# Rescheduling of the second and third cross-layer pieces and the MLP across batches on the scalar, vector and tensor engines

A Trainium2 kernel in raw Bass, reviewed for correctness before it was run.

## The reference

~~~python
import numpy as np
import jax
import jax.numpy as jnp
def _softmax(x, axis=-1):
    return jax.nn.softmax(x, axis=axis)
def _gelu(x):
    return jax.nn.gelu(x, approximate=True)
def _silu(x):
    return jax.nn.silu(x)
def _sigmoid(x):
    return jax.nn.sigmoid(x)
def _layernorm(x, axis=-1, eps=1e-05):
    m = jnp.mean(x, axis=axis, keepdims=True)
    v = jnp.var(x, axis=axis, keepdims=True)
    return (x - m) / jnp.sqrt(v + eps)
def _scatter_add(tgt, idx, src, axis=0):
    return tgt.at[idx].add(src)
def _segment_sum(src, seg, n):
    return jax.ops.segment_sum(src, seg, n)
kernel_name = 'mk_dlrm_tower_d1_rec_r8_be876a'
def setup_inputs(seed: int=0):
    np.random.seed(seed)
    _w = jnp.asarray
    def _rec_inputs():
        import jax
        import jax.numpy as jnp
        _tk = jax.random.key(seed)
        dense_ctx = jax.random.normal(jax.random.fold_in(_tk, 190), (2048, 16), jnp.float32)
        ids = jnp.stack([jax.random.randint(jax.random.fold_in(_tk, 200 + f), (2048,), 0, v, jnp.int32) for f, v in enumerate([1000, 1250, 1000, 12500, 1000, 1250, 1250, 12500, 1000, 12500, 12500, 12500, 1250, 1250, 12500, 1250])], axis=1)
        tbl_0 = 0.05 * jax.random.normal(jax.random.fold_in(_tk, 500 + 0), (1000, 256), jnp.float32)
        tbl_1 = 0.05 * jax.random.normal(jax.random.fold_in(_tk, 500 + 1), (1250, 256), jnp.float32)
        tbl_2 = 0.05 * jax.random.normal(jax.random.fold_in(_tk, 500 + 2), (1000, 256), jnp.float32)
        tbl_3 = 0.05 * jax.random.normal(jax.random.fold_in(_tk, 500 + 3), (12500, 256), jnp.float32)
        tbl_4 = 0.05 * jax.random.normal(jax.random.fold_in(_tk, 500 + 4), (1000, 256), jnp.float32)
        tbl_5 = 0.05 * jax.random.normal(jax.random.fold_in(_tk, 500 + 5), (1250, 256), jnp.float32)
        tbl_6 = 0.05 * jax.random.normal(jax.random.fold_in(_tk, 500 + 6), (1250, 256), jnp.float32)
        tbl_7 = 0.05 * jax.random.normal(jax.random.fold_in(_tk, 500 + 7), (12500, 256), jnp.float32)
        tbl_8 = 0.05 * jax.random.normal(jax.random.fold_in(_tk, 500 + 8), (1000, 256), jnp.float32)
        tbl_9 = 0.05 * jax.random.normal(jax.random.fold_in(_tk, 500 + 9), (12500, 256), jnp.float32)
        tbl_10 = 0.05 * jax.random.normal(jax.random.fold_in(_tk, 500 + 10), (12500, 256), jnp.float32)
        tbl_11 = 0.05 * jax.random.normal(jax.random.fold_in(_tk, 500 + 11), (12500, 256), jnp.float32)
        tbl_12 = 0.05 * jax.random.normal(jax.random.fold_in(_tk, 500 + 12), (1250, 256), jnp.float32)
        tbl_13 = 0.05 * jax.random.normal(jax.random.fold_in(_tk, 500 + 13), (1250, 256), jnp.float32)
        tbl_14 = 0.05 * jax.random.normal(jax.random.fold_in(_tk, 500 + 14), (12500, 256), jnp.float32)
        tbl_15 = 0.05 * jax.random.normal(jax.random.fold_in(_tk, 500 + 15), (1250, 256), jnp.float32)
        _rk = jax.random.fold_in(_tk, 7)
        W_top1 = 0.125 * jax.random.normal(jax.random.fold_in(_tk, 801), (64, 512), jnp.float32)
        W_top2 = 0.0441942 * jax.random.normal(jax.random.fold_in(_tk, 802), (512, 256), jnp.float32)
        W_top3 = 0.0625 * jax.random.normal(jax.random.fold_in(_tk, 803), (256, 1), jnp.float32)
        b_top1 = jnp.zeros((512,), jnp.float32)
        b_top2 = jnp.zeros((256,), jnp.float32)
        return (dense_ctx, ids, tbl_0, tbl_1, tbl_2, tbl_3, tbl_4, tbl_5, tbl_6, tbl_7, tbl_8, tbl_9, tbl_10, tbl_11, tbl_12, tbl_13, tbl_14, tbl_15, W_top1, b_top1, W_top2, b_top2, W_top3)
    dense_ctx, ids, tbl_0, tbl_1, tbl_2, tbl_3, tbl_4, tbl_5, tbl_6, tbl_7, tbl_8, tbl_9, tbl_10, tbl_11, tbl_12, tbl_13, tbl_14, tbl_15, W_top1, b_top1, W_top2, b_top2, W_top3 = _rec_inputs()
    def _L0_rec_setup():
        import jax, jax.numpy as jnp
        import numpy as np
        B, F, E = (512, 16, 256)
        N_LAYERS = 3
        key = jax.random.key(seed)
        k1, k2, k3 = jax.random.split(key, 3)
        x = jax.random.normal(k1, (B, F, E), dtype=jnp.float32)
        Ws = jax.random.normal(k2, (N_LAYERS, F, F * F), dtype=jnp.float32) * 0.05
        bs = jax.random.normal(k3, (N_LAYERS, F), dtype=jnp.float32) * 0.05
        return {'x': x, 'Ws': Ws, 'bs': bs}
    _L0_rec_all = _L0_rec_setup()
    _L0_rec_in = {k: v for k, v in _L0_rec_all.items() if k in ('Ws', 'bs')}
    del _L0_rec_all
    return {'dense_ctx': dense_ctx, 'ids': ids, 'tbl_0': tbl_0, 'tbl_1': tbl_1, 'tbl_2': tbl_2, 'tbl_3': tbl_3, 'tbl_4': tbl_4, 'tbl_5': tbl_5, 'tbl_6': tbl_6, 'tbl_7': tbl_7, 'tbl_8': tbl_8, 'tbl_9': tbl_9, 'tbl_10': tbl_10, 'tbl_11': tbl_11, 'tbl_12': tbl_12, 'tbl_13': tbl_13, 'tbl_14': tbl_14, 'tbl_15': tbl_15, 'W_top1': W_top1, 'b_top1': b_top1, 'W_top2': W_top2, 'b_top2': b_top2, 'W_top3': W_top3, 'L0_rec_Ws': _L0_rec_in['Ws'], 'L0_rec_bs': _L0_rec_in['bs']}
def reference(dense_ctx, ids, tbl_0, tbl_1, tbl_2, tbl_3, tbl_4, tbl_5, tbl_6, tbl_7, tbl_8, tbl_9, tbl_10, tbl_11, tbl_12, tbl_13, tbl_14, tbl_15, W_top1, b_top1, W_top2, b_top2, W_top3, L0_rec_Ws, L0_rec_bs):
    import jax
    import jax.numpy as jnp
    def _L0_rec_ref(x, Ws, bs):
        import jax, jax.numpy as jnp
        import numpy as np
        B, F, E = (512, 16, 256)
        N_LAYERS = 3
        B_, F_, E_ = x.shape
        n_layers = Ws.shape[0]
        xk = x
        outs = []
        for i in range(n_layers):
            z = jnp.einsum('bfe,bge->bfge', x, xk).reshape(B_, F_ * F_, E_)
            z = jnp.swapaxes(z, 1, 2)
            z = jnp.einsum('bcl,oc->bol', z, Ws[i]) + bs[i][None, :, None]
            z = jax.nn.relu(z)
            z = jnp.sum(z, axis=-1)
            outs.append(z)
            xk = jnp.broadcast_to(z[:, :, None], (B_, F_, E_))
        return jnp.concatenate(outs, axis=1)
    e = jnp.stack([tbl_0[ids[:, 0]], tbl_1[ids[:, 1]], tbl_2[ids[:, 2]], tbl_3[ids[:, 3]], tbl_4[ids[:, 4]], tbl_5[ids[:, 5]], tbl_6[ids[:, 6]], tbl_7[ids[:, 7]], tbl_8[ids[:, 8]], tbl_9[ids[:, 9]], tbl_10[ids[:, 10]], tbl_11[ids[:, 11]], tbl_12[ids[:, 12]], tbl_13[ids[:, 13]], tbl_14[ids[:, 14]], tbl_15[ids[:, 15]]], axis=1)
    z = _L0_rec_ref(e, L0_rec_Ws, L0_rec_bs)
    z = z.reshape(z.shape[0], -1)
    h = jnp.concatenate([z, dense_ctx], axis=1)
    h = jnp.maximum(h @ W_top1 + b_top1, 0.0)
    h = jnp.maximum(h @ W_top2 + b_top2, 0.0)
    y = h @ W_top3
    return y
_drawn_inputs = setup_inputs
def setup_inputs(seed=0):
    import zlib
    import numpy as np
    out = dict(_drawn_inputs(seed))
    spreads = {'b_top1': (0.0, 2.0), 'b_top2': (0.0, 2.0)}
    factors = {'dense_ctx': 8.0}
    for name, (base, spread) in spreads.items():
        noise = np.random.default_rng([zlib.crc32(name.encode()), seed]).standard_normal(out[name].shape)
        drawn = base * np.exp(spread * noise) if base else spread * noise
        out[name] = jnp.asarray(drawn.astype(out[name].dtype))
    for name, factor in factors.items():
        out[name] = (out[name] * factor).astype(out[name].dtype)
    return out
~~~

## The kernel before

This version passed the check below.

~~~python
from contextlib import ExitStack
import numpy as np
import concourse.bass as bass
from concourse import mybir
F32 = mybir.dt.float32
BF16 = mybir.dt.bfloat16
I32 = mybir.dt.int32
U32 = mybir.dt.uint32
ALU = mybir.AluOpType
ACT = mybir.ActivationFunctionType
P = 128
NF = 16
E = 256
HALVES = E // P
NL = 3
GROUPS = 4
GR = P // GROUPS
NSETS = NF // 2 + 1
SET = NF * P
DVE_SETS = 6
NDVE = 2 * DVE_SETS - 1
NPOOL = 4
PROD_RING = 3
ORDER = (0, 7, 1, 8, 2, 3, 4, 5, 6)
ADDER = (0, 1, 2, 0, 3, 1, 2, 3, 0)
NGRP = (NSETS + 1) // 2
BANK = 512
TQ = 4
XPOSE_AT = (0, 3, 4, 5)
TF = NF * HALVES // TQ
PIECES = 2
PO = NF // PIECES
NTT = 2 * PIECES
NACC = 2 * NF
JUNK = 4
def build(nc, tables, ids, w0t, w12t, bias0, bias12, dense, w1, b1, w2, b2, w3,
          identity, sel_out, y_out):
    NB = ids.shape[1] // NF
    TURNS = NB // 2
    H1, H2 = w1.shape[1], w2.shape[1]
    M1, M2 = H1 // P, H2 // P
    MB = M1 + M2
    ND = dense.shape[2]
    KH = NL * NF + ND
    MC = 2 * P
    with ExitStack() as ctx:
        def sb(name, shape, dt=F32):
            return ctx.enter_context(nc.sbuf_tensor(name, shape, dt))
        def ps(name, shape):
            return ctx.enter_context(nc.psum_tensor(name, shape, F32))
        def sem(name):
            return ctx.enter_context(nc.semaphore(name))
        x_rows = sb("x_rows", [P, 2, NF, E])
        xt = sb("xt", [P, 2, HALVES, NF, P])
        sq = sb("sq", [P, HALVES, NF, P])
        prod = sb("prod", [P, PROD_RING, HALVES, NF, P])
        prod7 = sb("prod7", [P, HALVES, NF, P])
        prod8 = sb("prod8", [P, HALVES, NF // 2, P])
        relu0 = sb("relu0", [P, 2, 2 * BANK])
        zs_sb = sb("zs_sb", [P, BANK])
        yt_sb = sb("yt_sb", [P, BANK])
        y_sb = sb("y_sb", [P, 2, 2, NF, NF])
        outer = sb("outer", [P, PIECES, PO, NF, NF])
        junk = sb("junk", [P, JUNK, NF * NF], BF16)
        z_cur = sb("z_cur", [P, 2, NL, NF])
        dense_sb = sb("dense_sb", [P, NB, ND])
        cat = sb("cat", [P, 2, P])
        feat = sb("feat", [KH, MC])
        h1 = sb("h1", [P, M1, MC])
        h2 = sb("h2", [P, M2, MC])
        y_row = sb("y_row", [1, MC])
        ids_sb = sb("ids_sb", [P, NB * NF], I32)
        ids_cur = sb("ids_cur", [P, 2, NF], U32)
        w0_sb = sb("w0_sb", [P, HALVES, GR])
        w12_sb = sb("w12_sb", [P, HALVES, 2 * NF])
        bias0_sb = sb("bias0_sb", [P, 1])
        bias12_sb = sb("bias12_sb", [P, 2, NF])
        ident = sb("ident", [P, P])
        sel = sb("sel", [P, 2, GR])
        w1_sb = sb("w1_sb", [KH, H1])
        b1_sb = sb("b1_sb", [P, M1])
        w2_sb = sb("w2_sb", [P, M1, H2])
        b2_sb = sb("b2_sb", [P, M2])
        w3_sb = sb("w3_sb", [P, M2])
        z_ps = ps("z_ps", [P, 2, 2 * BANK])
        t_ps = ps("t_ps", [P, TF, P])
        zs_ps = ps("zs_ps", [P, BANK])
        turn_ps = ps("turn_ps", [P, BANK])
        setup_loaded = sem("setup_loaded")
        zeroed = sem("zeroed")
        ids_loaded = sem("ids_loaded")
        mlp_loaded = sem("mlp_loaded")
        ids_copied = sem("ids_copied")
        gathered = [[sem(f"gathered{par}{half}") for half in range(2)] for par in range(2)]
        batches_free = sem("batches_free")
        xpose_ready = sem("xpose_ready")
        xpose_moved = sem("xpose_moved")
        first_squared = sem("first_squared")
        dve_prod = sem("dve_prod")
        pool_prod = sem("pool_prod")
        set_done = sem("set_done")
        relu_done = sem("relu_done")
        pairs_summed = sem("pairs_summed")
        zs_moved = sem("zs_moved")
        z0_ready = sem("z0_ready")
        z0_moved = sem("z0_moved")
        yt_ready = sem("yt_ready")
        yt_moved = sem("yt_moved")
        y_ready = sem("y_ready")
        y_moved = sem("y_moved")
        outer_done = sem("outer_done")
        acc_done = sem("acc_done")
        z_stored = sem("z_stored")
        feat_ps_ready = sem("feat_ps_ready")
        feat_ready = sem("feat_ready")
        h_ready = sem("h_ready")
        h_done = sem("h_done")
        out_ready = sem("out_ready")
        out_copied = sem("out_copied")
        stored = sem("stored")
        SETUP_LOADS = 5 + GROUPS
        MLP_LOADS = 6
        GATHER = 16 * NF // 2
        block = ctx.enter_context(nc.Block())
        def mlp_ps(m):
            if m < M1:
                return t_ps[:, 2 * m:2 * m + 2, :].rearrange("p i s -> p (i s)")
            return turn_ps[:, (m - M1) * MC:(m - M1 + 1) * MC]
        def first_ps(q):
            return t_ps[:, :, :] if q in (0, 3) else z_ps[:, q - 1, :].rearrange("p (f s) -> p f s", f=TF)
        def done_sets(b, d):
            return NSETS * b + ORDER.index(d) + 1
        def columns(step):
            return BANK // 2 if ORDER[step] == NF // 2 else BANK
        @block.sync
        def _(sp):
            sp.dma_start(ids_sb[:, :], ids).then_inc(ids_loaded, 16)
            sp.dma_start(ident[:, :], identity).then_inc(setup_loaded, 16)
            sp.dma_start(w12_sb[:, :, :], w12t.rearrange("(h p) o -> p h o", p=P)).then_inc(setup_loaded, 16)
            sp.dma_start(sel[:, :, :], sel_out).then_inc(setup_loaded, 16)
            sp.dma_start(bias12_sb[:, :, :].rearrange("p l o -> p (l o)"),
                         bias12.to_broadcast([P, 2 * NF])).then_inc(setup_loaded, 16)
            sp.wait_ge(zeroed, 2)
            sp.dma_start(w0_sb[:, :, 0:NF], w0t.rearrange("(h p) o -> p h o", p=P)).then_inc(setup_loaded, 16)
            for j in range(GROUPS):
                sp.dma_start(bias0_sb[j * GR:j * GR + NF, :], bias0).then_inc(setup_loaded, 16)
            sp.dma_start(dense_sb[:, :, :], dense).then_inc(mlp_loaded, 16)
            sp.dma_start(w1_sb[:, :], w1).then_inc(mlp_loaded, 16)
            sp.dma_start(b1_sb[:, :], b1).then_inc(mlp_loaded, 16)
            sp.dma_start(w2_sb[:, :, :], w2.rearrange("(m p) n -> p m n", p=P)).then_inc(mlp_loaded, 16)
            sp.dma_start(b2_sb[:, :], b2).then_inc(mlp_loaded, 16)
            sp.dma_start(w3_sb[:, :], w3).then_inc(mlp_loaded, 16)
            with sp.Fori(0, TURNS) as turn:
                sp.wait_ge(out_copied, turn + 1)
                sp.dma_start(y_out[:, bass.ds(MC * turn, MC)], y_row[:, :]).then_inc(stored, 16)
            sp.wait_ge(stored, 16 * TURNS)
        @block.gpsimd
        def _(pool):
            def products_wrap(b, par, first):
                d = DVE_SETS
                pool.wait_ge(set_done, done_sets(b, d - PROD_RING))
                pool.tensor_tensor(prod[:, (d - 1) % PROD_RING, :, NF - d:NF, :], xt[:, par, :, NF - d:NF, :],
                                   xt[:, par, :, 0:d, :], ALU.mult).then_inc(pool_prod, 1)
            def gather(b, turn, par, first, wrap=None):
                if not first:
                    pool.wait_ge(gathered[par][0], GATHER * turn)
                    pool.wait_ge(gathered[par][1], GATHER * turn)
                pool.tensor_copy(ids_cur[:, par, :], ids_sb[:, bass.ds(NF * b, NF)]).then_inc(ids_copied, 1)
                if not first:
                    pool.wait_ge(xpose_ready, TQ * (b - 1))
                pool.wait_ge(ids_copied, b + 1)
                pool.sem_inc(batches_free, 1)
                for f in range(NF):
                    pool.indirect_dma_start(
                        out=x_rows[:, par, f, :], out_offset=None, in_=tables[f],
                        in_offset=bass.IndirectOffsetOnAxis(ap=ids_cur[:, par, f:f + 1], axis=0),
                    ).then_inc(gathered[par][f // (NF // 2)], 16)
                if wrap is not None:
                    products_wrap(*wrap)
            def products(b, par, first):
                pool.wait_ge(xpose_moved, TQ * (2 * b + 1))
                if not first:
                    pool.wait_ge(set_done, done_sets(b - 1, 7))
                d = 7
                pool.tensor_tensor(prod7[:, :, 0:NF - d, :], xt[:, par, :, 0:NF - d, :],
                                   xt[:, par, :, d:NF, :], ALU.mult).then_inc(pool_prod, 1)
                pool.tensor_tensor(prod7[:, :, NF - d:NF, :], xt[:, par, :, NF - d:NF, :],
                                   xt[:, par, :, 0:d, :], ALU.mult).then_inc(pool_prod, 1)
                if not first:
                    pool.wait_ge(set_done, done_sets(b - 1, 8))
                d = NF // 2
                pool.tensor_tensor(prod8[:, :, :, :], xt[:, par, :, 0:d, :],
                                   xt[:, par, :, d:NF, :], ALU.mult).then_inc(pool_prod, 1)
            pool.wait_ge(ids_loaded, 16)
            gather(0, 0, 0, True)
            gather(1, 0, 1, True)
            products(0, 0, True)
            gather(2, 1, 0, False, wrap=(0, 0, True))
            products(1, 1, False)
            gather(3, 1, 1, False, wrap=(1, 1, False))
            with pool.Fori(1, TURNS - 1) as turn:
                for par in range(2):
                    products(2 * turn + par, par, False)
                    gather(2 * turn + par + 2, turn + 1, par, False, wrap=(2 * turn + par, par, False))
            for par in range(2):
                products(NB - 2 + par, par, False)
                products_wrap(NB - 2 + par, par, False)
        @block.scalar
        def _(act):
            act.wait_ge(setup_loaded, 16 * SETUP_LOADS)
            def move_xt(b, par, q, first):
                half, f0 = q % 2, (q // 2) * TF
                act.wait_ge(xpose_ready, TQ * b + q + 1)
                if not first and q == 0:
                    act.wait_ge(dve_prod, NDVE * (b - 1))
                    act.wait_ge(pool_prod, NPOOL * (b - 1))
                    act.wait_ge(y_ready, b - 1)
                act.activation(xt[:, par, half, f0:f0 + TF, :], t_ps[:, :, :], ACT.Copy).then_inc(xpose_moved, 1)
                if q == 0:
                    act.wait_ge(set_done, done_sets(b - 1, 0))
                act.activation(sq[:, half, f0:f0 + TF, :], t_ps[:, :, :], ACT.Square).then_inc(xpose_moved, 1)
            def relu_group(b, par, g, early):
                act.wait_ge(set_done, NSETS * b + min(2 * g + 2, NSETS))
                if not early:
                    act.wait_ge(pairs_summed, NGRP * b + g - 1)
                ring = (NGRP * par + g) % 2
                n = BANK + columns(2 * g + 1) if 2 * g + 1 < NSETS else columns(2 * g)
                act.activation(relu0[:, ring, 0:n], z_ps[:, ring, 0:n], ACT.Relu,
                               bias=bias0_sb[:, :]).then_inc(relu_done, 1)
            def move_zs(b):
                act.wait_ge(pairs_summed, NGRP * (b + 1))
                act.activation(zs_sb[:, :], zs_ps[:, :], ACT.Copy).then_inc(zs_moved, 1)
            def move_yt(b):
                act.wait_ge(yt_ready, b + 1)
                act.activation(yt_sb[:, :], turn_ps[:, :], ACT.Copy).then_inc(yt_moved, 1)
            def move_y(b, par, first):
                act.wait_ge(y_ready, b + 1)
                if not first:
                    act.wait_ge(outer_done, NTT * (b - 1))
                act.activation(y_sb[:, par, :, :, :].rearrange("p l o (j i) -> p (l o) j i", j=GROUPS),
                               turn_ps[:, :].rearrange("p (i j c) -> p c j i", i=NF // GROUPS, j=GROUPS),
                               ACT.Copy).then_inc(y_moved, 1)
            def sum_piece(b, par, layer, piece, early):
                act.wait_ge(outer_done, NTT * b + PIECES * (layer - 1) + piece + 1)
                for i in range(PO):
                    o = PO * piece + i
                    if not (early and layer == 1 and o < JUNK):
                        act.wait_ge(acc_done, NACC * b + NF * (layer - 1) + o - JUNK + 1)
                    act.activation(junk[:, o % JUNK, :], outer[:, piece, i, :, :].rearrange("p f g -> p (f g)"),
                                   ACT.Relu, bias=bias12_sb[:, layer - 1, o:o + 1],
                                   accum_out=z_cur[:, par, layer, o:o + 1]).then_inc(acc_done, 1)
            def mlp_input(t):
                act.wait_ge(feat_ps_ready, t + 1)
                act.activation(feat[:, :], turn_ps[0:KH, 0:MC], ACT.Copy).then_inc(feat_ready, 1)
            def mlp_relu(t, m):
                if m % 2 == 0:
                    act.wait_ge(h_ready, MB // 2 * t + m // 2 + 1)
                src = mlp_ps(m)
                if m < M1:
                    act.activation(h1[:, m, :], src, ACT.Relu, bias=b1_sb[:, m:m + 1]).then_inc(h_done, 1)
                else:
                    act.activation(h2[:, m - M1, :], src, ACT.Relu,
                                   bias=b2_sb[:, m - M1:m - M1 + 1]).then_inc(h_done, 1)
            def mlp_output(t, first):
                act.wait_ge(out_ready, t + 1)
                if not first:
                    act.wait_ge(stored, 16 * t)
                act.activation(y_row[:, :], turn_ps[0:1, 0:MC], ACT.Copy).then_inc(out_copied, 1)
            def mlp_layer(t, layer):
                for m in (range(M1) if layer == 0 else range(M1, MB)):
                    mlp_relu(t, m)
            def batch(b, par, first, early, last, mlp=None, mlp_end=None):
                late = not first
                if late:
                    move_zs(b - 1)
                if mlp_end:
                    mlp_layer(mlp_end[0], 1)
                relu_group(b, par, 0, first)
                if not last:
                    move_xt(b + 1, 1 - par, 0, first)
                if mlp_end:
                    mlp_output(*mlp_end)
                if not last:
                    move_xt(b + 1, 1 - par, 1, first)
                relu_group(b, par, 1, first)
                if not last:
                    move_xt(b + 1, 1 - par, 2, first)
                move_yt(b)
                if late:
                    sum_piece(b - 1, 1 - par, 1, 0, early)
                relu_group(b, par, 2, False)
                move_y(b, par, early)
                if not last:
                    move_xt(b + 1, 1 - par, 3, first)
                if late:
                    sum_piece(b - 1, 1 - par, 1, 1, early)
                if mlp is not None:
                    mlp_input(mlp)
                relu_group(b, par, 3, False)
                if late:
                    sum_piece(b - 1, 1 - par, 2, 0, early)
                relu_group(b, par, 4, False)
                if mlp is not None:
                    mlp_layer(mlp, 0)
                if late:
                    sum_piece(b - 1, 1 - par, 2, 1, early)
            for q in range(TQ):
                half, f0 = q % 2, (q // 2) * TF
                act.wait_ge(xpose_ready, q + 1)
                act.activation(xt[:, 0, half, f0:f0 + TF, :], first_ps(q), ACT.Copy).then_inc(xpose_moved, 1)
            batch(0, 0, True, True, False)
            batch(1, 1, False, True, False)
            act.wait_ge(mlp_loaded, 16 * MLP_LOADS)
            batch(2, 0, False, False, False)
            batch(3, 1, False, False, False, mlp=0)
            batch(4, 0, False, False, False, mlp_end=(0, True))
            batch(5, 1, False, False, False, mlp=1)
            with act.Fori(3, TURNS - 1) as turn:
                batch(2 * turn, 0, False, False, False, mlp_end=(turn - 2, False))
                batch(2 * turn + 1, 1, False, False, False, mlp=turn - 1)
            batch(NB - 2, 0, False, False, False, mlp_end=(TURNS - 3, False))
            batch(NB - 1, 1, False, False, True, mlp=TURNS - 2)
            move_zs(NB - 1)
            mlp_layer(TURNS - 2, 1)
            mlp_output(TURNS - 2, False)
            for layer in (1, 2):
                for piece in range(PIECES):
                    sum_piece(NB - 1, 1, layer, piece, False)
            mlp_input(TURNS - 1)
            for layer in range(2):
                mlp_layer(TURNS - 1, layer)
            mlp_output(TURNS - 1, False)
        @block.vector
        def _(dve):
            dve.memset(w0_sb[:, :, :], 0.0).then_inc(zeroed, 1)
            dve.memset(bias0_sb[:, :], 0.0).then_inc(zeroed, 1)
            dve.memset(cat[:, :, KH:P], 0.0).then_inc(zeroed, 1)
            def products(b, par, d, first):
                ring = (d - 1) % PROD_RING
                if d == 1:
                    dve.wait_ge(xpose_moved, TQ * (2 * b + 1))
                if d > PROD_RING:
                    dve.wait_ge(set_done, done_sets(b, d - PROD_RING))
                elif not first:
                    dve.wait_ge(set_done, done_sets(b - 1, d + DVE_SETS - PROD_RING))
                dve.tensor_tensor(prod[:, ring, :, 0:NF - d, :], xt[:, par, :, 0:NF - d, :],
                                  xt[:, par, :, d:NF, :], ALU.mult).then_inc(dve_prod, 1)
                if d < DVE_SETS:
                    dve.tensor_tensor(prod[:, ring, :, NF - d:NF, :], xt[:, par, :, NF - d:NF, :],
                                      xt[:, par, :, 0:d, :], ALU.mult).then_inc(dve_prod, 1)
            def outer_piece(b, par, layer, piece, early):
                if layer == 1 and piece == 0:
                    dve.wait_ge(z0_ready, b + 1)
                    dve.tensor_copy(z_cur[:, par, 0, :], turn_ps[:, 0:NF]).then_inc(z0_moved, 1)
                    dve.wait_ge(z0_moved, b + 1)
                    dve.wait_ge(y_moved, b + 1)
                elif layer == 2 and piece == 0:
                    dve.wait_ge(acc_done, NACC * b + NF)
                if not (early and layer == 1):
                    dve.wait_ge(acc_done, NACC * b + NF * (layer - 1) + PO * (piece - 1))
                z = z_cur[:, par, layer - 1, :]
                y = y_sb[:, par, layer - 1, piece * PO:(piece + 1) * PO, :].rearrange("p o f -> p (o f)")
                dve.tensor_tensor(outer[:, piece, :, :, :].rearrange("p o f g -> p (o f) g"),
                                  y.unsqueeze(2).to_broadcast([P, PO * NF, NF]),
                                  z.unsqueeze(1).to_broadcast([P, PO * NF, NF]), ALU.mult).then_inc(outer_done, 1)
            def keep(b, turn, par, early):
                dve.wait_ge(acc_done, NACC * (b + 1))
                if not early:
                    dve.wait_ge(feat_ps_ready, turn)
                dve.tensor_copy(cat[:, par, 0:NL * NF],
                                z_cur[:, par, :, :].rearrange("p l o -> p (l o)")).then_inc(z_stored, 1)
                dve.tensor_copy(cat[:, par, NL * NF:KH].unsqueeze(1), dense_sb[:, bass.ds(b, 1), :]
                                ).then_inc(z_stored, 1)
            def batch(b, turn, par, first, early):
                late = not first
                products(b, par, 1, first)
                products(b, par, 2, first)
                if late and not early:
                    keep(b - 2, turn - 1, par, isinstance(turn, int) and turn == 1)
                products(b, par, 3, first)
                if late:
                    outer_piece(b - 1, 1 - par, 1, 0, early)
                products(b, par, 4, first)
                if late:
                    outer_piece(b - 1, 1 - par, 1, 1, early)
                products(b, par, 5, first)
                if late:
                    outer_piece(b - 1, 1 - par, 2, 0, early)
                products(b, par, 6, first)
                if late:
                    outer_piece(b - 1, 1 - par, 2, 1, early)
            for q in range(TQ):
                half, f0 = q % 2, (q // 2) * TF
                dve.wait_ge(xpose_moved, q + 1)
                x = xt[:, 0, half, f0:f0 + TF, :]
                dve.tensor_tensor(sq[:, half, f0:f0 + TF, :], x, x, ALU.mult).then_inc(first_squared, 1)
            batch(0, 0, 0, True, True)
            batch(1, 0, 1, False, True)
            dve.wait_ge(mlp_loaded, 16 * MLP_LOADS)
            for par in range(2):
                batch(2 + par, 1, par, False, False)
            with dve.Fori(2, TURNS) as turn:
                for par in range(2):
                    batch(2 * turn + par, turn, par, False, False)
            keep(NB - 2, TURNS - 1, 0, False)
            for layer in (1, 2):
                for piece in range(PIECES):
                    outer_piece(NB - 1, 1, layer, piece, False)
            keep(NB - 1, TURNS - 1, 1, False)
        @block.tensor
        def _(pe):
            pe.wait_ge(setup_loaded, 16 * SETUP_LOADS)
            def transposes(b, turn, par, q, first, hidden=None):
                half, f0 = q % 2, (q // 2) * TF
                if q % 2 == 0:
                    pe.wait_ge(gathered[par][q // 2], GATHER * (turn + 1))
                if hidden is not None:
                    pe.wait_ge(h_done, hidden)
                if first and q == 3:
                    pe.wait_ge(xpose_moved, 1)
                elif not first:
                    pe.wait_ge(xpose_moved, 2 * (TQ * b + q) - TQ)
                for i in range(TF):
                    mm = pe.transpose((first_ps(q) if first else t_ps)[:, i, :], x_rows[:, par, f0 + i, half * P:(half + 1) * P], ident[:, :])
                mm.then_inc(xpose_ready, 1)
            def form_yt(b, par, first):
                if not first:
                    pe.wait_ge(z0_moved, b)
                for half in range(HALVES):
                    for j in range(GROUPS):
                        mm = pe.matmul(turn_ps[j * GR:(j + 1) * GR, :], w12_sb[:, half, :],
                                       xt[:, par, half, j * GROUPS:(j + 1) * GROUPS, :],
                                       start=(half == 0), stop=(half == HALVES - 1))
                mm.then_inc(yt_ready, 1)
            def form_y(b):
                pe.wait_ge(yt_moved, b + 1)
                for i in range(NF // GROUPS):
                    mm = pe.transpose(turn_ps[:, i * P:(i + 1) * P], yt_sb[:, i * P:(i + 1) * P], ident[:, :])
                mm.then_inc(y_ready, 1)
            def form_z0(b, outputs=None):
                if outputs is not None:
                    pe.wait_ge(out_copied, outputs)
                pe.wait_ge(zs_moved, b + 1)
                pe.wait_ge(y_moved, b + 1)
                for i in range(BANK // P):
                    mm = pe.matmul(turn_ps[:, 0:NF], zs_sb[:, i * P:(i + 1) * P], sel[:, 0, 0:NF],
                                   start=(i == 0), stop=(i == BANK // P - 1))
                mm.then_inc(z0_ready, 1)
            def contract(b, par, step, first):
                d = ORDER[step]
                ring = (NGRP * par + step // 2) % 2
                if step % 2 == 0 and not (first and step < 4):
                    pe.wait_ge(relu_done, NGRP * b + step // 2 - 1)
                if d == 0:
                    pe.wait_ge(xpose_moved, TQ * (2 * b + 1))
                    if first:
                        pe.wait_ge(first_squared, TQ)
                elif d <= DVE_SETS:
                    pe.wait_ge(dve_prod, NDVE * b + min(2 * d, NDVE))
                if d == DVE_SETS:
                    pe.wait_ge(pool_prod, NPOOL * (b + 1))
                elif d > DVE_SETS:
                    pe.wait_ge(pool_prod, NPOOL * b + (2 if d == 7 else 3))
                src = (sq[:, :, :, :] if d == 0 else prod7[:, :, :, :] if d == 7 else
                       prod8[:, :, :, :] if d == 8 else prod[:, (d - 1) % PROD_RING, :, :, :])
                pairs = columns(step) // P
                col = (step % 2) * BANK
                for half in range(HALVES):
                    for j in range(GROUPS):
                        mm = pe.matmul(z_ps[j * GR:(j + 1) * GR, ring, col:col + pairs * P], w0_sb[:, half, :],
                                       src[:, half, j * pairs:(j + 1) * pairs, :],
                                       start=(half == 0), stop=(half == HALVES - 1))
                mm.then_inc(set_done, 1)
            def sum_pairs(b, par, g, first):
                ring = (NGRP * par + g) % 2
                pe.wait_ge(relu_done, NGRP * b + g + 1)
                if g == 0 and not first:
                    pe.wait_ge(zs_moved, b)
                for k in range(2 * g, min(2 * g + 2, NSETS)):
                    n = columns(k)
                    j = ADDER[k]
                    mm = pe.matmul(zs_ps[j * GR:(j + 1) * GR, 0:n],
                                   sel[:, 0 if ORDER[k] == 0 else 1, :],
                                   relu0[:, ring, (k % 2) * BANK:(k % 2) * BANK + n],
                                   start=(j not in ADDER[:k]), stop=(j not in ADDER[k + 1:]), skip_group_check=True)
                mm.then_inc(pairs_summed, 1)
            def mlp_input(t, y_moves):
                pe.wait_ge(z_stored, 4 * (t + 1))
                pe.wait_ge(y_moved, y_moves)
                for i in range(2):
                    mm = pe.transpose(turn_ps[:, i * P:(i + 1) * P], cat[:, i, :], ident[:, :])
                mm.then_inc(feat_ps_ready, 1)
            def mlp_pair(t, i, moved=None):
                if moved is not None:
                    pe.wait_ge(xpose_moved, moved)
                if i == 0:
                    pe.wait_ge(feat_ready, t + 1)
                elif 2 * i == M1:
                    pe.wait_ge(h_done, MB * t + M1)
                for m in (2 * i, 2 * i + 1):
                    if m < M1:
                        mm = pe.matmul(mlp_ps(m), w1_sb[:, m * P:(m + 1) * P], feat[:, :], start=True, stop=True)
                    else:
                        for k in range(M1):
                            mm = pe.matmul(mlp_ps(m), w2_sb[:, k, (m - M1) * P:(m - M1 + 1) * P], h1[:, k, :],
                                           start=(k == 0), stop=(k == M1 - 1))
                mm.then_inc(h_ready, 1)
            def mlp_output(t):
                pe.wait_ge(h_done, MB * (t + 1))
                for k in range(M2):
                    mm = pe.matmul(turn_ps[0:1, 0:MC], w3_sb[:, k:k + 1], h2[:, k, :],
                                   start=(k == 0), stop=(k == M2 - 1))
                mm.then_inc(out_ready, 1)
            def batch(b, turn, par, first, last, mlp=None, mlp_end=None):
                for k in range(NSETS):
                    if k in (2, 4, 6, 8):
                        sum_pairs(b, par, k // 2 - 1, first)
                    contract(b, par, k, first)
                    if k == 0 and not first:
                        sum_pairs(b - 1, 1 - par, NGRP - 1, False)
                    if mlp_end is not None and k == 1:
                        mlp_output(mlp_end)
                    if k in XPOSE_AT and not last:
                        q = XPOSE_AT.index(k)
                        hidden = MB * mlp_end + M1 if mlp_end is not None and q == 0 else None
                        transposes(b + 1, turn + par, 1 - par, q, False, hidden)
                    if mlp_end is not None and k == 0:
                        mlp_pair(mlp_end, M1 // 2)
                    if k == 2 and not first:
                        form_z0(b - 1, None if mlp_end is None else mlp_end + 1)
                    if k == 4:
                        form_yt(b, par, first)
                    if k == 5:
                        form_y(b)
                    if mlp is not None and k == 6:
                        mlp_input(mlp, b + 1)
                    if mlp is not None and k == 7:
                        mlp_pair(mlp, 0, TQ * (2 * (b if last else b + 1) + 1))
                        mlp_pair(mlp, 1)
            for q in range(TQ):
                transposes(0, 0, 0, q, True)
            batch(0, 0, 0, True, False)
            batch(1, 0, 1, False, False)
            pe.wait_ge(mlp_loaded, 16 * MLP_LOADS)
            pe.wait_ge(zeroed, 3)
            batch(2, 1, 0, False, False)
            batch(3, 1, 1, False, False, mlp=0)
            batch(4, 2, 0, False, False, mlp_end=0)
            batch(5, 2, 1, False, False, mlp=1)
            with pe.Fori(3, TURNS - 1) as turn:
                batch(2 * turn, turn, 0, False, False, mlp_end=turn - 2)
                batch(2 * turn + 1, turn, 1, False, False, mlp=turn - 1)
            batch(NB - 2, TURNS - 1, 0, False, False, mlp_end=TURNS - 3)
            batch(NB - 1, TURNS - 1, 1, False, True, mlp=TURNS - 2)
            sum_pairs(NB - 1, 1, NGRP - 1, False)
            mlp_pair(TURNS - 2, M1 // 2)
            mlp_output(TURNS - 2)
            form_z0(NB - 1, TURNS - 1)
            mlp_input(TURNS - 1, NB)
            for i in range(MB // 2):
                mlp_pair(TURNS - 1, i)
            mlp_output(TURNS - 1)
def kernel(**inputs):
    import concourse.bacc as bacc
    from concourse.bass_utils import run_bass_kernel_spmd as run
    a = {k: np.asarray(v) for k, v in inputs.items()}
    n = a["ids"].shape[0]
    nb = n // P
    ws = a["L0_rec_Ws"]
    bs = a["L0_rec_bs"]
    sel = np.zeros((GROUPS, GR, 2, GR), np.float32)
    for o in range(NF):
        sel[:, o, 0, o] = 1.0
        sel[:, o, 1, o] = 2.0
    arrays = {f"tbl_{f}": a[f"tbl_{f}"] for f in range(NF)}
    arrays |= {
        "ids": a["ids"].reshape(nb, P, NF).transpose(1, 0, 2).reshape(P, nb * NF),
        "w0t": ws[0].T,
        "w12t": ws[1:].reshape(2 * NF, E).T,
        "bias0": bs[0].reshape(NF, 1),
        "bias12": bs[1:].reshape(1, 2 * NF),
        "dense": a["dense_ctx"].reshape(nb, P, -1).transpose(1, 0, 2),
        "w1": a["W_top1"],
        "b1": a["b_top1"].reshape(-1, P).T,
        "w2": a["W_top2"],
        "b2": a["b_top2"].reshape(-1, P).T,
        "w3": a["W_top3"].reshape(-1, P).T,
        "identity": np.eye(P, dtype=np.float32),
        "sel_out": sel.reshape(P, 2, GR),
    }
    arrays = {k: np.ascontiguousarray(v) for k, v in arrays.items()}
    nc = bacc.Bacc("TRN2", target_bir_lowering=False, num_devices=1)
    args = [nc.dram_tensor(f"in_{k}", v.shape, mybir.dt.from_np(v.dtype), kind="ExternalInput").ap()
            for k, v in arrays.items()]
    out = nc.dram_tensor("out_y", (1, n), F32, kind="ExternalOutput").ap()
    build(nc, args[:NF], *args[NF:], out)
    r = run(nc, [{f"in_{k}": v for k, v in arrays.items()}], core_ids=[0])
    return r.results[0]["out_y"].reshape(n, 1)
~~~

## The change

The change spreads the tail of each batch over two following batches. Layer 1 of batch b-1 and layer 2 of batch b-2 now run inside batch b, and the top MLP lags two turns behind: its input and first layer sit in the even batch, its second layer and output in the odd one. Transposes for the next batch move to steps 0, 2, 4 and 4, so that every engine has ready work beside the set contractions. All three engines now share one `batch(b, turn, par, age, last)` form with six peeled batches, a loop and a drained tail.

~~~diff
--- before.py
+++ after.py
@@ -19,15 +19,16 @@
 SET = NF * P
 DVE_SETS = 6
 NDVE = 2 * DVE_SETS - 1
 NPOOL = 4
+PEELED = 6
 PROD_RING = 3
 ORDER = (0, 7, 1, 8, 2, 3, 4, 5, 6)
 ADDER = (0, 1, 2, 0, 3, 1, 2, 3, 0)
 NGRP = (NSETS + 1) // 2
 BANK = 512
 TQ = 4
-XPOSE_AT = (0, 3, 4, 5)
+XPOSE_AT = (0, 2, 4, 4)
 TF = NF * HALVES // TQ
 PIECES = 2
 PO = NF // PIECES
 NTT = 2 * PIECES
@@ -268,69 +269,72 @@
                 act.activation(y_row[:, :], turn_ps[0:1, 0:MC], ACT.Copy).then_inc(out_copied, 1)
             def mlp_layer(t, layer):
                 for m in (range(M1) if layer == 0 else range(M1, MB)):
                     mlp_relu(t, m)
-            def batch(b, par, first, early, last, mlp=None, mlp_end=None):
-                late = not first
-                if late:
+            def batch(b, turn, par, age, last=False):
+                first = age == 0
+                mlp = turn - 2 if age > 3 else None
+                if age > 0:
                     move_zs(b - 1)
-                if mlp_end:
-                    mlp_layer(mlp_end[0], 1)
+                if mlp is not None and par == 0:
+                    mlp_input(mlp)
                 relu_group(b, par, 0, first)
                 if not last:
                     move_xt(b + 1, 1 - par, 0, first)
-                if mlp_end:
-                    mlp_output(*mlp_end)
+                relu_group(b, par, 1, first)
+                if mlp is not None and par == 1:
+                    mlp_layer(mlp, 1)
                 if not last:
                     move_xt(b + 1, 1 - par, 1, first)
-                relu_group(b, par, 1, first)
+                if mlp is not None and par == 1:
+                    mlp_output(mlp, age == 5)
+                if age > 1:
+                    sum_piece(b - 2, par, 2, 0, False)
                 if not last:
                     move_xt(b + 1, 1 - par, 2, first)
-                move_yt(b)
-                if late:
-                    sum_piece(b - 1, 1 - par, 1, 0, early)
-                relu_group(b, par, 2, False)
-                move_y(b, par, early)
+                if age > 1:
+                    sum_piece(b - 2, par, 2, 1, False)
                 if not last:
                     move_xt(b + 1, 1 - par, 3, first)
-                if late:
-                    sum_piece(b - 1, 1 - par, 1, 1, early)
-                if mlp is not None:
-                    mlp_input(mlp)
+                relu_group(b, par, 2, False)
+                if age > 0:
+                    sum_piece(b - 1, 1 - par, 1, 0, age == 1)
+                move_yt(b)
+                if age > 0:
+                    sum_piece(b - 1, 1 - par, 1, 1, age == 1)
+                move_y(b, par, age < 2)
                 relu_group(b, par, 3, False)
-                if late:
-                    sum_piece(b - 1, 1 - par, 2, 0, early)
+                if mlp is not None and par == 0:
+                    mlp_layer(mlp, 0)
+                if last:
+                    sum_piece(b - 1, 1 - par, 2, 0, False)
                 relu_group(b, par, 4, False)
-                if mlp is not None:
-                    mlp_layer(mlp, 0)
-                if late:
-                    sum_piece(b - 1, 1 - par, 2, 1, early)
             for q in range(TQ):
                 half, f0 = q % 2, (q // 2) * TF
                 act.wait_ge(xpose_ready, q + 1)
                 act.activation(xt[:, 0, half, f0:f0 + TF, :], first_ps(q), ACT.Copy).then_inc(xpose_moved, 1)
-            batch(0, 0, True, True, False)
-            batch(1, 1, False, True, False)
-            act.wait_ge(mlp_loaded, 16 * MLP_LOADS)
-            batch(2, 0, False, False, False)
-            batch(3, 1, False, False, False, mlp=0)
-            batch(4, 0, False, False, False, mlp_end=(0, True))
-            batch(5, 1, False, False, False, mlp=1)
-            with act.Fori(3, TURNS - 1) as turn:
-                batch(2 * turn, 0, False, False, False, mlp_end=(turn - 2, False))
-                batch(2 * turn + 1, 1, False, False, False, mlp=turn - 1)
-            batch(NB - 2, 0, False, False, False, mlp_end=(TURNS - 3, False))
-            batch(NB - 1, 1, False, False, True, mlp=TURNS - 2)
+            for b in range(PEELED):
+                if b == 4:
+                    act.wait_ge(mlp_loaded, 16 * MLP_LOADS)
+                batch(b, b // 2, b % 2, b)
+            with act.Fori(PEELED // 2, TURNS - 1) as turn:
+                for par in range(2):
+                    batch(2 * turn + par, turn, par, PEELED)
+            batch(NB - 2, TURNS - 1, 0, PEELED)
+            batch(NB - 1, TURNS - 1, 1, PEELED, last=True)
             move_zs(NB - 1)
-            mlp_layer(TURNS - 2, 1)
-            mlp_output(TURNS - 2, False)
-            for layer in (1, 2):
-                for piece in range(PIECES):
-                    sum_piece(NB - 1, 1, layer, piece, False)
-            mlp_input(TURNS - 1)
-            for layer in range(2):
-                mlp_layer(TURNS - 1, layer)
-            mlp_output(TURNS - 1, False)
+            sum_piece(NB - 2, 0, 2, 1, False)
+            for piece in range(PIECES):
+                sum_piece(NB - 1, 1, 1, piece, False)
+            for t in (TURNS - 2, TURNS - 1):
+                mlp_input(t)
+                mlp_layer(t, 0)
+                if t == TURNS - 2:
+                    sum_piece(NB - 1, 1, 2, 0, False)
+                mlp_layer(t, 1)
+                if t == TURNS - 2:
+                    sum_piece(NB - 1, 1, 2, 1, False)
+                mlp_output(t, False)
         @block.vector
         def _(dve):
             dve.memset(w0_sb[:, :, :], 0.0).then_inc(zeroed, 1)
             dve.memset(bias0_sb[:, :], 0.0).then_inc(zeroed, 1)
@@ -370,43 +374,50 @@
                 dve.tensor_copy(cat[:, par, 0:NL * NF],
                                 z_cur[:, par, :, :].rearrange("p l o -> p (l o)")).then_inc(z_stored, 1)
                 dve.tensor_copy(cat[:, par, NL * NF:KH].unsqueeze(1), dense_sb[:, bass.ds(b, 1), :]
                                 ).then_inc(z_stored, 1)
-            def batch(b, turn, par, first, early):
-                late = not first
-                products(b, par, 1, first)
-                products(b, par, 2, first)
-                if late and not early:
-                    keep(b - 2, turn - 1, par, isinstance(turn, int) and turn == 1)
-                products(b, par, 3, first)
-                if late:
-                    outer_piece(b - 1, 1 - par, 1, 0, early)
-                products(b, par, 4, first)
-                if late:
-                    outer_piece(b - 1, 1 - par, 1, 1, early)
-                products(b, par, 5, first)
-                if late:
-                    outer_piece(b - 1, 1 - par, 2, 0, early)
-                products(b, par, 6, first)
-                if late:
-                    outer_piece(b - 1, 1 - par, 2, 1, early)
+            def batch(b, turn, par, age, last=False):
+                products(b, par, 1, age == 0)
+                if age > 1:
+                    outer_piece(b - 2, par, 2, 0, False)
+                products(b, par, 2, age == 0)
+                if age > 1:
+                    outer_piece(b - 2, par, 2, 1, False)
+                products(b, par, 3, age == 0)
+                if age > 0:
+                    outer_piece(b - 1, 1 - par, 1, 0, age == 1)
+                if not last:
+                    products(b, par, 4, age == 0)
+                if age > 0:
+                    outer_piece(b - 1, 1 - par, 1, 1, age == 1)
+                if last:
+                    products(b, par, 4, age == 0)
+                products(b, par, 5, age == 0)
+                if age > 1:
+                    keep(b - 2, turn - 1, par, age < 4)
+                if last:
+                    outer_piece(b - 1, 1 - par, 2, 0, False)
+                products(b, par, 6, age == 0)
             for q in range(TQ):
                 half, f0 = q % 2, (q // 2) * TF
                 dve.wait_ge(xpose_moved, q + 1)
                 x = xt[:, 0, half, f0:f0 + TF, :]
                 dve.tensor_tensor(sq[:, half, f0:f0 + TF, :], x, x, ALU.mult).then_inc(first_squared, 1)
-            batch(0, 0, 0, True, True)
-            batch(1, 0, 1, False, True)
-            dve.wait_ge(mlp_loaded, 16 * MLP_LOADS)
-            for par in range(2):
-                batch(2 + par, 1, par, False, False)
-            with dve.Fori(2, TURNS) as turn:
+            for b in range(PEELED):
+                if b == 2:
+                    dve.wait_ge(mlp_loaded, 16 * MLP_LOADS)
+                batch(b, b // 2, b % 2, b)
+            with dve.Fori(PEELED // 2, TURNS - 1) as turn:
                 for par in range(2):
-                    batch(2 * turn + par, turn, par, False, False)
+                    batch(2 * turn + par, turn, par, PEELED)
+            batch(NB - 2, TURNS - 1, 0, PEELED)
+            batch(NB - 1, TURNS - 1, 1, PEELED, last=True)
+            outer_piece(NB - 2, 0, 2, 1, False)
+            for piece in range(PIECES):
+                outer_piece(NB - 1, 1, 1, piece, False)
             keep(NB - 2, TURNS - 1, 0, False)
-            for layer in (1, 2):
-                for piece in range(PIECES):
-                    outer_piece(NB - 1, 1, layer, piece, False)
+            for piece in range(PIECES):
+                outer_piece(NB - 1, 1, 2, piece, False)
             keep(NB - 1, TURNS - 1, 1, False)
         @block.tensor
         def _(pe):
             pe.wait_ge(setup_loaded, 16 * SETUP_LOADS)
@@ -436,11 +447,13 @@
                 pe.wait_ge(yt_moved, b + 1)
                 for i in range(NF // GROUPS):
                     mm = pe.transpose(turn_ps[:, i * P:(i + 1) * P], yt_sb[:, i * P:(i + 1) * P], ident[:, :])
                 mm.then_inc(y_ready, 1)
-            def form_z0(b, outputs=None):
-                if outputs is not None:
-                    pe.wait_ge(out_copied, outputs)
+            def form_z0(b, mlp, par):
+                if mlp is not None and par == 0:
+                    pe.wait_ge(feat_ready, mlp + 1)
+                elif mlp is not None:
+                    pe.wait_ge(out_copied, mlp + 1)
                 pe.wait_ge(zs_moved, b + 1)
                 pe.wait_ge(y_moved, b + 1)
                 for i in range(BANK // P):
                     mm = pe.matmul(turn_ps[:, 0:NF], zs_sb[:, i * P:(i + 1) * P], sel[:, 0, 0:NF],
@@ -510,57 +523,58 @@
                 for k in range(M2):
                     mm = pe.matmul(turn_ps[0:1, 0:MC], w3_sb[:, k:k + 1], h2[:, k, :],
                                    start=(k == 0), stop=(k == M2 - 1))
                 mm.then_inc(out_ready, 1)
-            def batch(b, turn, par, first, last, mlp=None, mlp_end=None):
+            def batch(b, turn, par, age, last=False):
+                first = age == 0
+                mlp = turn - 2 if age > 3 else None
                 for k in range(NSETS):
                     if k in (2, 4, 6, 8):
                         sum_pairs(b, par, k // 2 - 1, first)
                     contract(b, par, k, first)
-                    if k == 0 and not first:
+                    if k == 0 and age > 0:
                         sum_pairs(b - 1, 1 - par, NGRP - 1, False)
-                    if mlp_end is not None and k == 1:
-                        mlp_output(mlp_end)
-                    if k in XPOSE_AT and not last:
-                        q = XPOSE_AT.index(k)
-                        hidden = MB * mlp_end + M1 if mlp_end is not None and q == 0 else None
-                        transposes(b + 1, turn + par, 1 - par, q, False, hidden)
-                    if mlp_end is not None and k == 0:
-                        mlp_pair(mlp_end, M1 // 2)
-                    if k == 2 and not first:
-                        form_z0(b - 1, None if mlp_end is None else mlp_end + 1)
-                    if k == 4:
+                    if mlp is not None and (k, par) == (0, 0):
+                        mlp_input(mlp, b)
+                    if mlp is not None and (k, par) == (1, 1):
+                        mlp_pair(mlp, M1 // 2)
+                    if mlp is not None and (k, par) == (3, 1):
+                        mlp_output(mlp)
+                    if k == 4 and age > 0:
+                        form_z0(b - 1, mlp, par)
+                    for q in range(TQ):
+                        if XPOSE_AT[q] == k and not last:
+                            hidden = MB * mlp + M1 if mlp is not None and par == 1 and q == 0 else None
+                            transposes(b + 1, turn + par, 1 - par, q, False, hidden)
+                    if k == 5:
                         form_yt(b, par, first)
-                    if k == 5:
+                    if k == 6:
                         form_y(b)
-                    if mlp is not None and k == 6:
-                        mlp_input(mlp, b + 1)
-                    if mlp is not None and k == 7:
-                        mlp_pair(mlp, 0, TQ * (2 * (b if last else b + 1) + 1))
+                    if mlp is not None and (k, par) == (7, 0):
+                        mlp_pair(mlp, 0, TQ * (2 * b + 3))
                         mlp_pair(mlp, 1)
             for q in range(TQ):
                 transposes(0, 0, 0, q, True)
-            batch(0, 0, 0, True, False)
-            batch(1, 0, 1, False, False)
-            pe.wait_ge(mlp_loaded, 16 * MLP_LOADS)
-            pe.wait_ge(zeroed, 3)
-            batch(2, 1, 0, False, False)
-            batch(3, 1, 1, False, False, mlp=0)
-            batch(4, 2, 0, False, False, mlp_end=0)
-            batch(5, 2, 1, False, False, mlp=1)
-            with pe.Fori(3, TURNS - 1) as turn:
-                batch(2 * turn, turn, 0, False, False, mlp_end=turn - 2)
-                batch(2 * turn + 1, turn, 1, False, False, mlp=turn - 1)
-            batch(NB - 2, TURNS - 1, 0, False, False, mlp_end=TURNS - 3)
-            batch(NB - 1, TURNS - 1, 1, False, True, mlp=TURNS - 2)
+            for b in range(PEELED):
+                if b == 4:
+                    pe.wait_ge(mlp_loaded, 16 * MLP_LOADS)
+                    pe.wait_ge(zeroed, 3)
+                batch(b, b // 2, b % 2, b)
+            with pe.Fori(PEELED // 2, TURNS - 1) as turn:
+                for par in range(2):
+                    batch(2 * turn + par, turn, par, PEELED)
+            batch(NB - 2, TURNS - 1, 0, PEELED)
+            batch(NB - 1, TURNS - 1, 1, PEELED, last=True)
             sum_pairs(NB - 1, 1, NGRP - 1, False)
-            mlp_pair(TURNS - 2, M1 // 2)
-            mlp_output(TURNS - 2)
-            form_z0(NB - 1, TURNS - 1)
-            mlp_input(TURNS - 1, NB)
-            for i in range(MB // 2):
-                mlp_pair(TURNS - 1, i)
-            mlp_output(TURNS - 1)
+            form_z0(NB - 1, None, 0)
+            pe.wait_ge(z0_moved, NB)
+            for t in (TURNS - 2, TURNS - 1):
+                if t == TURNS - 1:
+                    pe.wait_ge(out_copied, t)
+                mlp_input(t, NB)
+                for i in range(MB // 2):
+                    mlp_pair(t, i)
+                mlp_output(t)
 def kernel(**inputs):
     import concourse.bacc as bacc
     from concourse.bass_utils import run_bass_kernel_spmd as run
     a = {k: np.asarray(v) for k, v in inputs.items()}
~~~

## The check

The check is the build for the chip, then a run in the instruction-level simulator with its race detector on. The run must end, and the outputs must be finite and agree with the reference within bounds. The ways it can end:

A. it passes
B. a data race: two accesses to the same memory (SBUF, PSUM or DRAM) that nothing orders, a PSUM bank conflict among them
C. a semaphore race: a wait that different increments can meet, or an increment or clear that is not ordered with a wait and can change what the wait sees
D. deadlock or hang: instructions wait on each other for ever, whether the build finds the cycle, the simulator stops, or the run times out
E. NaN or inf turns up in an output or on the way
F. wrong values: finite, but they differ from the reference by more than the check allows
G. a read of memory that was never written or still holds another tile's data, or an access out of bounds
H. the build refuses the kernel: no space, an operand or instruction that the hardware rules do not allow, or a check of the builder such as low-precision accumulation
I. the chip stops the program with an error

## The review, before the run

Sizes: NB = 16, TURNS = 8, M1 = 4, MB = 6. The peeled batches are 0–5, the loop covers turns 3–6, then batches 14 and 15 and a tail. MLP turns are t = 0 (batches 4–5), 1–4 (loop), 5 (batches 14–15), and 6 and 7 (tail), so all eight run.

**Order of outer_done and acc_done.** The waits use linear counts such as `NACC * b + NF * (layer - 1) + o - JUNK + 1`, so splitting the layers must not reorder the pieces. Batch b issues (b-2, layer 2, both pieces) and then (b-1, layer 1, both pieces). Concatenated, that is (0,1), (0,2), (1,1), (1,2), and so on.
- The last batch adds (14,2,0). The tail continues with (14,2,1), (15,1,*), (15,2,*), identically on ACT and DVE.
- `outer[piece]` is reused only after its previous eight sums.

**turn_ps, the bank with most owners.**
- Even batch: `mlp_input(mlp, b)` waits `y_moved` ≥ b, and `form_z0` waits `feat_ready`. `form_yt` waits `z0_moved`, and `form_y` waits `yt_moved`.
- Odd batch: `mlp_pair(mlp, 2)` writes the whole bank and waits only `h_done` ≥ 6t+4. The bank's last reader is `move_y` of the preceding even batch. ACT runs that before `mlp_layer(mlp, 0)`, whose increments make up 6t+4, so ACT's in-order completion orders the two.
- The old code leaned on the same property elsewhere. ACT overwrites `z_cur` after `keep` with only a later `outer_done`. `zs_sb` is reused on a later PE increment.
- `mlp_output` then waits `h_done` 6(t+1), and `form_z0` waits `out_copied`.
- Tail: `z0_moved` ≥ 16 precedes input 6, and `out_copied` ≥ 7 precedes input 7.

**t_ps.** Each transpose waits `xpose_moved` ≥ 8(b+1)-4+2q, exactly the moves issued before it. Hence q2 and q3 back to back at step 4 merely stall until both q2 activations finish. `mlp_pair(mlp, 0, TQ * (2 * b + 3))` waits for every move of b+1. The odd batch's q0 waits `h_done` 6t+4.

**Deadlock, walked in order.**
- Group-1 relu needs d=1 and d=8. Before d=8, PE issues q1, which needs the q0 moves, and ACT has already done those.
- In the odd batch, `mlp_output` on PE needs `mlp_layer(mlp, 1)`, which needs only step 1's pair. ACT copies the output before it waits for q2, which lies behind `form_z0`.
- `outer_piece(b-1, 1, 0)` needs z0 from step 4 and the sum (b-2,2,0), which ACT issues before q2.
- `form_yt` then gets `z0_moved`, and `move_yt` and `move_y` follow.
- Batch 15: (14,2,0) needs 464 sums, reached by (14,1,1). That depends on nothing after products 4.
- Tail: `keep(14)` needs `feat_ps_ready` ≥ 7, from input 6, which needs `z_stored` ≥ 28. `keep(13)` supplied that.

**z_cur, y_sb, cat.**
- `keep(b-2)` in batch b follows its layer-2 sums through acc_done ≥ 32(b-1), and precedes the next writes of that parity in batch b+1.
- `move_y(b)` waits outer_done ≥ 4(b-1), covering the later layer-2 read of `y_sb[par]`.
- `keep(2T+p)` waits `feat_ps_ready` ≥ T. It is skipped for ages 2 and 3, where `cat` has no earlier reader.

**xt, sq, zs_sb, yt_sb, feat, h1, h2.** `xt` is rewritten after `dve_prod`, `pool_prod` and `y_ready` of batch b-1, and `sq` after d=0 of batch b. The other buffers are rewritten on a later PE increment than their last read.

**Start and loads.** `dense_sb` is awaited on DVE before batch 2. MLP weights and the `cat` memset are awaited before batch 4. `mlp_output(mlp, age == 5)` skips `stored` only for t = 0. Gather code, operand shapes and arithmetic are unchanged.

Least trusted: the odd batch's `mlp_pair(mlp, M1 // 2)` on `turn_ps`, which rests on ACT program order rather than on a direct `y_moved` wait.

Chances: A 87%, B 5%, C 1%, D 3%, E 0.5%, F 1.5%, G 0.5%, H 1%, I 0.5%.
Forecast: A.

## The result

The version passed the check.

## An earlier try

An earlier version of this change failed with a data race:

~~~text
PsumBankConflict: PSUM bank conflict (core 0): PE WRITE(turn_ps) and the earlier Activation READ(turn_ps) both use PSUM bank 7, partitions 0-31, and nothing orders them: the earlier instruction is Activation instruction #820 and engine PE is only synchronized with Activation instructions through #819. Two engines may not access one 2048-byte PSUM bank within the same 32-partition quadrant at the same time, reads included and whether or not their bytes overlap (here partitions 0-0 on Activation and 0-127 on PE): the bank is one single-ported RAM per partition and the hardware does not arbitrate. On trn2 the NEFF runs to completion and NRT reports TRAINIUM_NC_ERROR_TYPE_PSUM_COLLISION (NRT_EXEC_COMPLETED_WITH_ERR, code 1004), a colliding read can return corrupted data and a colliding Activation or DVE write is mostly dropped; measured for every pairing of a PE write, an Activation read or write and a DVE read or write in one block, clean across quadrants and across banks. Order the two with a semaphore wait, or put them on different banks. (neuron-cc's scheduler fences such pairs, in a pass concourse does not run; Tile serializes the accesses to each PSUM bank.)
[cut]
~~~

From that version to this one:

~~~diff
--- before.py
+++ after.py
@@ -568,6 +568,8 @@
             form_z0(NB - 1, None, 0)
             pe.wait_ge(z0_moved, NB)
             for t in (TURNS - 2, TURNS - 1):
+                if t == TURNS - 1:
+                    pe.wait_ge(out_copied, t)
                 mlp_input(t, NB)
                 for i in range(MB // 2):
                     mlp_pair(t, i)
~~~

## Why

The passing run covers 16 batches: six peeled, turns 3 to 6 in the loop, then batches 14 and 15 and the drained tail. The earlier try decides one place. The rest is argued from the code and agrees with the clean run.

**The tail on `turn_ps`, decided by the earlier try.** The failing read covered partition 0 only. The only ACT read of that shape is `act.activation(y_row[:, :], turn_ps[0:1, 0:MC], ACT.Copy)`. The only later difference is this wait before the second tail input:

`pe.wait_ge(out_copied, t)`

With t = 7 it asks for seven output copies, those of turns 0 to 6.

Without it, `mlp_input(7, NB)` waited for `z_stored` ≥ 32 and `y_moved` ≥ 16.
- The last `z_stored` increments come from `keep(15)`, which waits for `acc_done` ≥ 512.
- The new ACT tail issues `sum_piece(NB - 1, 1, 2, 1, False)` just before `mlp_output(6, False)`. Sum number 512 is therefore the last ACT work ahead of the output copy.
- The chain stopped one activation short. The message's "only synchronized with Activation instructions through #819", against a read at #820, fits this, though the numbering is not printed.

The old tail ran output 6 before the sums of batch 15, and its `form_z0(NB - 1, TURNS - 1)` also waited for seven copies. The move lost both protections.

**The first tail input.** `mlp_input(6, NB)` needs `z_stored` ≥ 28, which `keep(13)` supplies inside batch 15. DVE copies z0 of batch 15 out of `turn_ps` only later. So `pe.wait_ge(z0_moved, NB)` is the direct order between that DVE read and the transposes. In the batches, `form_yt` does this job with `pe.wait_ge(z0_moved, b)`. A version without this `z0_moved` wait was not run.

**`turn_ps` inside a turn.** In the even batch, `mlp_input(mlp, b)` follows `y_moved` ≥ b, and `form_z0` waits for `feat_ready`. In the odd batch, `mlp_pair(mlp, M1 // 2)` waits for `h_done` ≥ 6t+4. ACT raises that in `mlp_layer(mlp, 0)`, after `move_y` of the even batch. Then `form_z0` waits for `out_copied` ≥ t+1. The order after `move_y` also holds a second way: at step 0 of the odd batch, `sum_pairs(b - 1, 1 - par, NGRP - 1, False)` waits for `relu_done` ≥ 5b, and ACT raises the last of these after `move_y` too. Moving the first-layer relus ahead of `move_y` would take away the `h_done` order and leave the `relu_done` one (not run).

**Linear counts of pieces.** ACT and DVE both issue (b-2, layer 2) before (b-1, layer 1). The global order stays (0,1), (0,2), (1,1), (1,2), so `outer_done` and `acc_done` totals keep their meaning. In the last batch and the tail both engines use the same order: (14,2,0), (14,2,1), (15,1,*), (15,2,*). Swapping the two layers in one engine's batch would break that order, and the engines would wait on each other (not run).

**`t_ps`.** The transposes of b+1 wait for 8b+4+2q moves, exactly the number issued before piece q. Of the two pieces at step 4, the second simply waits for the first's moves. `TQ * (2 * b + 3)` = 8b+12 holds `mlp_pair(mlp, 0)` until all moves of b+1 are done. In the odd batch `hidden` holds q0 until the hidden relus have read `t_ps`.

**Progress in the tail.** On DVE, `keep(14)` stands after both layer-1 pieces of batch 15 and waits for `feat_ps_ready` ≥ 7. The waits placed before PE's input 6 are `z_stored` ≥ 28, `y_moved` ≥ 16 and `z0_moved` ≥ 16. None of these is raised behind `keep(14)`, so its wait closes no cycle with them.

**Not settled.** No run removes any of the other waits, so which of them are strictly needed is not shown. Speed is not shown either.

## On a chip

The pass leaves open whether a chip run meets no PSUM collision in the places that rest on ACT program order, such as `move_y` before `mlp_layer(mlp, 0)`; no chip run is shown. The Trainium skill, page "PSUM — Partial Sum Buffer", supports that order: it says ScalarE's queue is strict FIFO and that an increment attached to an engine instruction fires on completion. It also says that a collision raises error 1004, and that colliding reads can return wrong data even without the error near the edge of the overlap.

## The review in hindsight

The forecast was right. The step that bears on the earlier failure was the walk over `turn_ps` owner by owner, with the clause "Tail: `z0_moved` ≥ 16 precedes input 6, and `out_copied` ≥ 7 precedes input 7." The second half is the line the earlier try lacked, and its absence was a reported bank conflict.

The weighing was less good. The review placed least trust in the odd batch's `mlp_pair(mlp, M1 // 2)`, which passed and which `relu_done` ≥ 5b also orders after `move_y`. On `turn_ps` it gave the tail one clause and did not ask what would order output 6 against input 7 without the wait. Following `z_stored` ≥ 32 back through `keep(15)` to `acc_done` ≥ 512 shows that the chain ends just before `mlp_output(6, False)` on ACT. That would have shown the tail's `out_copied` wait to be essential.

## What to carry to other kernels

When work is moved within the engines' schedules, walk the drained tail separately: a wait that loop code supplies through a neighbouring step may have no counterpart there. For each rewrite of a shared PSUM bank, name the last reader and follow the writer's waits back to a point in that reader's program order. A chain that ends one instruction before the read does not order that read, as the earlier try showed, even when the partitions read are a small part of those written.
